# A change to a kernel

A Trainium2 kernel in raw Bass. Each change is traced through the code before it is run; then its result is given, and at the end why.

## The inputs

From the reference program:

~~~python
kernel_name = 'mk_gps_d1_gnn_r8_58dd70'
~~~

The reference program's inputs, by name, type and shape:

~~~text
x: float32 [1250, 1024]
src: int32 [40000]
dst: int32 [40000]
edge_weight: float32 [40000]
L0_gnn_W: float32 [1024, 1024]
L0_gnn_b: float32 [1024]
L0_mix_W_qkv: float32 [1024, 3072]
L0_mix_b_qkv: float32 [3072]
L0_mix_W_proj: float32 [1024, 1024]
L0_mix_b_proj: float32 [1024]
L0_ffn_router_weight: float32 [8, 1024]
L0_ffn_ff_pre_act_weight: float32 [8, 512, 1024]
L0_ffn_gate_weight: float32 [8, 512, 1024]
L0_ffn_ff_post_act_weight: float32 [8, 1024, 512]
~~~

## The kernel

This version passes the check below. Parts that the changes do not touch are left out, as marked.

~~~python
from contextlib import ExitStack, contextmanager
import concourse.bass as bass
from concourse import mybir
F32 = mybir.dt.float32
FR = mybir.dt.float32r
BF16 = mybir.dt.bfloat16
I32 = mybir.dt.int32
ALU = mybir.AluOpType
ACT = mybir.ActivationFunctionType
X = mybir.AxisListType.X
T = 1250
TT = 125
NT = T // TT
D = 1024
HC = D // 128
SC = 512
NG = 8
HG = 2
PAIRS = 4
KVW = 129
AW = 130
QCUT = [0, 418, 834, 1250]
UNITS = 2 * NT + 3 * PAIRS
NE = 40000
EC = NE // TT
BC = 8
EB = BC * TT
NBLK = EC // BC
BPG = NBLK // HG
NB = NT * NT
CHUNK = 128
NCH = -(-((NE + NB * (CHUNK - 1)) // CHUNK) // 4) * 4
BW = 129
MAGIC = 1.5 * 2.0**23
NX = 8
DFF = 512
FC = DFF // 128
CAP = 391
CAPR = CAP + 1
CA = CAPR // 4
EPS = 1.1920929e-07
LNEPS = 1e-05
class Count:
    def __init__(self, engine, sem):
        self.engine, self.sem, self.n = engine, sem, 0
    def then(self, instruction):
        instruction.then_inc(self.sem, 1)
        self.n = self.n + 1
        self.engine.wait_ge(self.sem, self.n)
    @contextmanager
    def loop(self, it, times, per):
        start = self.n
        self.n = start + it * per
        self.used = 0
        before = self.n
        inner = Body(self, before, per)
        yield inner
        assert inner.k == per, f"the body raises its semaphore {inner.k} times"
        self.n = start + times * per
class Body:
    def __init__(self, count, base, per):
        self.count, self.base, self.k = count, base, 0
    def then(self, instruction):
        instruction.then_inc(self.count.sem, 1)
        self.k += 1
        self.count.engine.wait_ge(self.count.sem, self.base + self.k)
def build(nc, x, edges_n, edges_c, w_c, wmain, bqkv, bg, wr_t, wpre, wgate, wpost, out, debug=None):
    with ExitStack() as ctx:
        names = [0]
        def at(off, shape, dt, name):
            t = nc.alloc_sbuf_tensor_at(name, shape, dt, offset=BASE + off)
            size = 4 if dt != BF16 else 2
            for n in shape[1:]:
                size *= n
            assert BASE + off + size <= nc.sbuf_usable_end, (name, BASE + off + size - nc.sbuf_usable_end)
            return t
        def sem(name):
            return ctx.enter_context(nc.semaphore(name))
        def dram(name, shape, dt=F32):
            return nc.dram_tensor(name, shape, dt).ap()
        BASE = -(-nc.sbuf_base // 32) * 32
        A = 0
        SL = A + 81920
        RAW = SL + 32768
        WR = RAW + 16384
        RR = WR + NB * BW * 4 + 16
        RR = -(-RR // 32) * 32
        xt_hi = at(A, [128, HC, T], FR, "xt_hi")
        xt_lo = at(A + 40000, [128, HC, T], FR, "xt_lo")
        s0_hi = at(SL, [128, 8, SC], FR, "s0_hi")
        s0_lo = at(SL + 16384, [128, 8, SC], FR, "s0_lo")
# ... lines 92 to 116 left out
        adj = at(WR, [TT, NB * BW], F32, "adj")
# ... lines 118 to 123 left out
        def take(nbytes):
            nonlocal o
            r = o
            o += -(-nbytes // 32) * 32
            return r
# ... lines 129 to 131 left out
        iota = at(take(500), [128, TT], F32, "iota")
# ... lines 133 to 135 left out
        offs = at(take(NCH * 4), [1, NCH], I32, "offs")
        stats = at(take(48), [TT, 2, 6], F32, "stats")
        mv = at(take(8), [TT, 2], F32, "mv")
        rstd = at(take(8), [TT, 2], F32, "rstd")
# ... lines 140 to 145 left out
        carry = at(take(4), [NB, 1], F32, "carry")
        zt = at(take(32), [TT, 2, 2, 2], F32, "zt")
        pw = at(take(4), [1, 1], F32, "pw")
        CST = o
        br = at(take(4000), [NB, 2, EB], BF16, "br")
        oht = at(take(2000), [NB, EB], BF16, "oht")
        sm = at(take(4000), [NB, EB], F32, "sm")
        RECO = o
        rec = at(take(EC * 16), [TT, EC, 4], F32, "rec")
        pk = at(take(64), [TT, 2, BC], F32, "pk")
        idx = at(take(64), [TT, 2, BC], I32, "idx")
        rs = at(take(256), [TT, 2, BC, 4], F32, "rs")
        t_b = at(take(4096), [128, 2, SC], F32, "t_b")
        e_b = at(take(4096), [128, 2, SC], F32, "e_b")
        rl = at(CST, [128, NCH, 4], F32, "rl")
        ohs = at(RECO, [128, 2, 128], F32, "ohs")
        ohd = at(RECO + 1024, [128, 2, 128], F32, "ohd")
        mvt = at(RECO + 2048, [128, 2, 128], F32, "mvt")
        y_hi = at(A, [TT, NT, D], FR, "y_hi")
        y_lo = at(A + 40960, [TT, NT, D], FR, "y_lo")
        yraw = at(RAW, [TT, 4, D], F32, "yraw")
        w_hi = at(CST, [TT, NT, TT], FR, "w_hi")
        w_lo = at(CST + 5024, [TT, NT, TT], FR, "w_lo")
        bgb = at(SL, [TT, D], F32, "bgb")
        xt2 = at(SL + 4096, [TT, 2, D], F32, "xt2")
        at2 = at(SL + 12288, [TT, 2, D], F32, "at2")
        gt2 = at(SL + 20480, [TT, 2, D], F32, "gt2")
# ... lines 173 to 176 left out
        MW = TT * NT * (NT + 1) // 2
# ... lines 178 to 199 left out
        P = ctx.enter_context(nc.psum_tensor("P", [128, 8, 512], F32))
        bkt_d = dram("bkt_d", [NE], BF16)
        hist_d = dram("hist_d", [NB])
        rec_d = dram("rec_d", [128 * NCH, 4])
# ... lines 204 to 213 left out
        act_step = sem("act_step")
# ... lines 215 to 231 left out
        w_used = sem("w_used")
        bias_in = sem("bias_in")
        bias_free = sem("bias_free")
        proj = sem("proj")
# ... lines 236 to 245 left out
        br_in = [sem(f"br_in{i}") for i in range(2)]
        br_free = sem("br_free")
        sm_ok = sem("sm_ok")
        rs_ok = sem("rs_ok")
        scat = [sem(f"scat{i}") for i in range(2)]
        ein_zero = sem("ein_zero")
        g_evac = sem("g_evac")
        y_st = [sem(f"y_st{i}") for i in range(2)]
        rl_in = sem("rl_in")
        oh_ok = sem("oh_ok")
        mv_ok = sem("mv_ok")
        oh_free = sem("oh_free")
        acc_free = sem("acc_free")
        ch_mm = sem("ch_mm")
        nrm_ok = sem("nrm_ok")
        nrm_sq = sem("nrm_sq")
        nsc_ok = sem("nsc_ok")
        y_in = [sem(f"y_in{i}") for i in range(4)]
        yh_ok = sem("yh_ok")
        yl_ok = sem("yl_ok")
        wh_ok = sem("wh_ok")
        wl_ok = sem("wl_ok")
# ... lines 268 to 311 left out
        MOE = 8 * NG
# ... lines 313 to 326 left out
        def _(sp):
            def load_group(g, first=False):
                for p in range(4):
                    if not first:
                        sp.wait_ge(lo_ok, g * 8 + 2 * p - 6)
                    sp.dma_start(raw[:, 2 * p:2 * p + 2, :], wm_v[:, g, 2 * p:2 * p + 2, :]).then_inc(raw_in[p], 16)
# ... lines 333 to 342 left out
                for j in range(PAIRS):
                    sp.wait_ge(at_evac, cg * 20 + 5 * j + 6)
                    sp.dma_start(attn_v[:, :, cg * PAIRS + j, :], sa[:, j % 2, :, :]).then_inc(sa_st[j % 2], 16)
            load_group(7)
            for g in range(2):
                with sp.Fori(0, NT // 2) as it:
                    for c in range(2):
                        sp.wait_ge(g_evac, it * 2 + (g * NT + c + 1))
                        sp.dma_start(y_v[:, it * 2 + c, g, :], t_b[0:TT, c, :]).then_inc(y_st[c], 16)
            for c in range(2):
                sp.wait_ge(scat[c], 16 + 16 * BC * NBLK // 2)
            sp.wait_ge(rs_ok, NBLK)
            sp.dma_start(rl[:, :, :], rec_d.rearrange("(p k) f -> p k f", p=128)).then_inc(rl_in, 16)
            sp.wait_ge(g_evac, 2 * NT)
            sp.dma_start(bgb[:, :], bg.partition_broadcast(TT)).then_inc(bg_in, 16)
            for c in range(2):
                sp.wait_ge(y_st[c], 16 * NT)
                sp.wait_ge(sa_st[c], 64)
            for j in range(NT):
                if j >= 4:
                    sp.wait_ge(yl_ok, j - 3)
                sp.dma_start(yraw[:, j % 4, :], yt_v[:, j, :]).then_inc(y_in[j % 4], 16)
# ... lines 365 to 386 left out
            def load_moe(e, k, src):
                for p in range(4):
                    sp.wait_ge(lo_ok, e * 24 + (MOE + 8 * k + 2 * p - 6))
                    sp.dma_start(raw[:, 2 * p:2 * p + 2, :], src[:, 2 * p:2 * p + 2, :]).then_inc(raw_in[p], 16)
# ... lines 391 to 421 left out
        def _(act):
# ... lines 423 to 427 left out
            def split_hi(g, dst, first=False, src=None):
                for s in range(8):
                    act.wait_ge(raw_in[s // 2], g * 16 + 16)
                    if not first:
                        act.wait_ge(w_used, g * 8 + (s - 7))
                    act.copy(dst[:, s, :], raw[:, s, :]).then_inc(hi_ok, 1)
            split_hi(0, s0_hi, first=True)
            with act.Fori(0, NT // 2) as it:
                for c in range(2):
                    act.wait_ge(var_ok, it * 2 + (c + 1))
                    act.activation(rstd[:, 0:1], rstd[:, 1:2], ACT.Sqrt).then_inc(std_ok, 1)
                    act.wait_ge(tr_done, it * 2 + (c + 1))
                    act.copy(xt_hi[:, :, bass.ds(it * 250 + c * TT, TT)].rearrange("p (b h) t -> p b h t", b=2),
# ... lines 441 to 447 left out
            def load_rows(cg, b):
                act.wait_ge(br_free, cg * BPG + (b + 1))
                act.dma_start(br[:, b % 2, :],
                              bkt_d[bass.ds(cg * (BPG * EB) + b * EB, EB)].partition_broadcast(NB)).then_inc(br_in[b % 2], 16)
            with act.Fori(0, HG) as cg:
                act.wait_ge(bias_free, cg + 1)
                for k in range(2):
                    act.dma_start(bkv[:, k, :], bqkv[bass.ds(cg * SC + (k + 1) * D, SC)].partition_broadcast(TT)).then_inc(bias_in, 16)
                act.dma_start(bq[:, :], bqkv[bass.ds(cg * SC, SC)].rearrange("(j p) -> p j", p=128),
                              allow_slow_non_contiguous=True).then_inc(bias_in, 16)
                for i in range(NT):
                    act.wait_ge(kv_evac, cg * 20 + (i + 1))
                    if i >= 2:
                        act.wait_ge(phik_ok, cg * NT + (i - 1))
                    act.activation(e_b[0:TT, i % 2, :], t_b[0:TT, i % 2, :], ACT.Exp).then_inc(act_step, 1)
                    act.activation(t_b[0:TT, i % 2, :], t_b[0:TT, i % 2, :], ACT.Relu).then_inc(er, 1)
                    if i == NT - 2:
                        split_hi(cg * 3 + 1, s0_hi)
# ... lines 466 to 473 left out
                for q in range(3 * PAIRS):
                    j, n = q // 3, QCUT[q % 3 + 1] - QCUT[q % 3]
                    if q == 3 * PAIRS - 1:
                        split_hi(cg * 3 + 3, s0_hi)
                    act.wait_ge(proj, cg * UNITS + (2 * NT + q + 1))
                    if q >= 2:
                        act.wait_ge(phiq_ok, cg * 12 + (q - 1))
                    act.activation(e_b[:, q % 2, 0:n], P[:, q % 4, 0:n], ACT.Exp, bias=bq[:, j:j + 1]).then_inc(act_step, 1)
                    act.activation(t_b[:, q % 2, 0:n], P[:, q % 4, 0:n], ACT.Relu, bias=bq[:, j:j + 1]).then_inc(q_evac, 1)
                    if q + 9 < BPG:
                        load_rows(cg, q + 9)
            act.wait_ge(phiq_ok, 24)
            for g in range(2):
                for i in range(NT):
                    n = g * NT + i
                    act.wait_ge(proj, HG * UNITS + n + 1)
                    if n >= 2:
                        act.wait_ge(y_st[i % 2], 16 * (n // 2))
                    act.copy(t_b[0:TT, i % 2, :], P[0:TT, n % 4, :]).then_inc(g_evac, 1)
                    if g == 0 and i == NT - 2:
                        split_hi(7, s0_hi)
            zv = ein_d.rearrange("(p r) (h n) -> p (r h) n", p=128 - 16, h=2)
            act.dma_start(zv, zero[0:112, None, :].broadcast_to([112, NX * CAPR // 112 * 2, SC])).then_inc(ein_zero, 16)
            act.wait_ge(rl_in, 16)
            with act.Fori(0, NCH // 2) as it:
                for c in range(2):
                    act.wait_ge(oh_ok, it * 2 + (c + 1))
                    act.activation(mvt[:, c, 0:TT], ohd[:, c, 0:TT], ACT.Copy, scale=rl[:, bass.ds(it * 2 + c, 1), 2]).then_inc(act_step, 1)
                    act.copy(mvt[:, c, TT:TT + 2], rl[:, bass.ds(it * 2 + c, 1), 2:4].rearrange("p a b -> p (a b)")).then_inc(mv_ok, 1)
            act.wait_ge(nrm_ok, 1)
            act.activation(nrm[:, :, :], nrm[:, :, :], ACT.Sqrt).then_inc(nrm_sq, 1)
            act.wait_ge(nsc_ok, 1)
            act.wait_ge(w_used, 8 * NG)
            for j in range(NT):
                act.wait_ge(y_in[j % 4], 16 * (j // 4 + 1))
                act.activation(y_hi[:, j, :], yraw[:, j % 4, :], ACT.Copy, scale=nsc[:, 0, j:j + 1]).then_inc(yh_ok, 1)
            def adj_hi(i, h):
                act.copy(w_hi[:, 5 * h:5 * h + 5, :],
                         adj[:, bass.ds(i * (NT * BW) + h * (5 * BW), 5 * BW)].rearrange("p (j c) -> p j c", c=BW)[:, :, 0:TT]).then_inc(wh_ok, 1)
            for h in range(2):
                adj_hi(0, h)
            with act.Fori(0, NT) as i:
                act.wait_ge(var2, i + 1)
                act.activation(rstd[:, 0:1], rstd[:, 1:2], ACT.Sqrt).then_inc(std2, 1)
            with act.Fori(0, NT // 2) as it:
                for c in range(2):
                    act.wait_ge(tr2, it * 2 + (c + 1))
                    act.copy(h2t[:, c, :, :].rearrange("p (b h) t -> p b (h t)", b=2), P[:, 2 * c:2 * c + 2, 0:500]).then_inc(h2t_ok, 1)
            act.wait_ge(dmax_ok, 1)
            act.activation(small["pr"][:, :, :], small["pr"][:, :, :], ACT.Exp).then_inc(exp_ok, 1)
# ... lines 524 to 528 left out
            def split_moe(e, k, dst):
                for s in range(8):
                    act.wait_ge(raw_in[s // 2], e * 48 + 16 * (NG + k + 1))
                    if k == 0:
                        act.wait_ge(w_used, e * 24 + (MOE - 24 + s + 1 + 0))
                    else:
                        act.wait_ge(w_used, e * 24 + (MOE - 24 + 8 * k + s + 1))
                    act.copy(dst[:, s, :], raw[:, s, :]).then_inc(hi_ok, 1)
            def ex_split_hi(e1):
                for h in range(HC):
                    act.wait_ge(etr, e1 * 8 + (h + 1))
                    act.copy(ex_hi[:, h, :], P[:, h % 2, 0:CAPR]).then_inc(exh, 1)
            act.wait_ge(lg_evac, NT)
            act.wait_ge(vb_mm, NT)
# ... lines 543 to 548 left out
            def swiglu(e):
                for m in range(FC):
                    act.wait_ge(pg_mm, e * FC + (m + 1))
                    if m >= 2:
                        act.wait_ge(gf_ok, e * FC + (m - 1))
                    act.activation(sg[:, m % 2, :], P[:, 4 + m % 2, 0:CAPR], ACT.Silu).then_inc(sg_ok, 1)
                    act.wait_ge(gf_ok, e * FC + (m + 1))
                    act.copy(g_hi[:, m, :], gf[:, m % 2, :]).then_inc(gh_ok, 1)
            def results(e):
                for u in range(0, 8, 2):
                    act.wait_ge(dn_mm, e * 8 + (u + 1))
                    act.wait_ge(eo_st[u % 4], e * 32 + 16 * (u // 4))
                    act.copy(eo[:, u % 4, :], P[0:CA, 6 + u % 2, :]).then_inc(eo_ok, 1)
            with act.Fori(0, NX - 1) as e:
                swiglu(e)
# ... lines 564 to 570 left out
        def _(pool):
# ... lines 572 to 578 left out
            nc.gpsimd.iota(iota[:, :], [[1, TT]], base=0, channel_multiplier=0,
                           allow_small_or_imprecise_dtypes=True).then_inc(const_ok, 1)
            nc.gpsimd.iota(iotap[:, :], [[1, 1]], base=0, channel_multiplier=1,
                           allow_small_or_imprecise_dtypes=True).then_inc(const_ok, 1)
            nc.gpsimd.iota(iotak[:, :], [[1, NCH]], base=0, channel_multiplier=0,
                           allow_small_or_imprecise_dtypes=True).then_inc(const_ok, 1)
            nc.gpsimd.affine_select(out=upper[:, :], in_=ones[0:NB, 0:NB], compare_op=ALU.is_ge, fill=0.0, base=0,
                                    pattern=[[1, NB]], channel_multiplier=-1).then_inc(const_ok, 1)
            nc.gpsimd.affine_select(out=lower[:, :], in_=ones[0:TT, 0:TT], compare_op=ALU.is_ge, fill=0.0, base=-1,
                                    pattern=[[-1, TT]], channel_multiplier=1).then_inc(const_ok, 1)
# ... lines 589 to 591 left out
            nc.gpsimd.affine_select(out=mask80[:, :, :], in_=mask80[:, :, :], compare_op=ALU.is_ge, fill=0.0, base=9,
                                    pattern=[[10, 8], [0, 10]], channel_multiplier=-1).then_inc(const_ok, 1)
            pool.wait_ge(const_ok, 1)
            rz = rec_d.rearrange("(p k) f -> p (k f)", p=128).rearrange("p (r n) -> p r n", r=4)
            for c in range(2):
                pool.dma_start(rz[:, 2 * c:2 * c + 2, :],
                               zero[:, None, 0:NCH].broadcast_to([128, 2, NCH])).then_inc(scat[c], 16)
            for c in range(2):
                pool.wait_ge(scat[c], 16)
            with pool.Fori(0, NBLK // 2) as it:
                for c in range(2):
                    pool.wait_ge(rs_ok, it * 2 + (c + 1))
                    pool.wait_ge(pool_step, it * 2 + (steps.n + c))
                    nc.gpsimd.tensor_tensor(pw[:, :], ones[0:1, 0:1], ones[0:1, 0:1], ALU.add).then_inc(pool_step, 1)
                    for k in range(BC):
                        pool.indirect_dma_start(out=rec_d, out_offset=bass.IndirectOffsetOnAxis(ap=idx[:, c, k:k + 1], axis=0),
                                                in_=rs[:, c, k, :], in_offset=None, bounds_check=128 * NCH - 1,
                                                oob_is_err=True).then_inc(scat[c], 16)
            with pool.Fori(0, NT // 2) as it:
                for c in range(2):
                    pool.wait_ge(res_in[c], it * 32 + 32)
                    nc.gpsimd.tensor_tensor(xt2[:, c, :], xt2[:, c, :], at2[:, c, :], ALU.add).then_inc(res_ok, 1)
            pool.wait_ge(x2_ok, NT)
            nc.gpsimd.iota(io8[:, :], [[1, NX]], base=-NX, channel_multiplier=0,
                           allow_small_or_imprecise_dtypes=True).then_inc(const_ok, 1)
            nc.gpsimd.iota(io392[:, :], [[CAPR, NX]], base=0, channel_multiplier=0,
                           allow_small_or_imprecise_dtypes=True).then_inc(const_ok, 1)
            nc.gpsimd.iota(small["left"][:, :], [[-TT, NT]], base=T - 1, channel_multiplier=-1,
                           allow_small_or_imprecise_dtypes=True).then_inc(const_ok, 1)
            pool.wait_ge(ein_zero, 16)
            pool.wait_ge(sidx_ok, 1)
            pool.wait_ge(h2_in, 16)
            for i in range(NT):
                for k in range(2):
                    pool.indirect_dma_start(out=ein_d, out_offset=bass.IndirectOffsetOnAxis(ap=sidx[:, k, i:i + 1], axis=0),
                                            in_=h2a[:, i, :], in_offset=None, bounds_check=NX * CAPR - 1,
                                            oob_is_err=False).then_inc(ein_st, 16)
            pool.wait_ge(dn_mm, NX * 8)
            for c in range(4):
                pool.wait_ge(eo_st[c], 16 * 2 * NX)
            for i in range(NT):
                if i >= 2:
                    pool.wait_ge(o_ok, i - 1)
                for k, dst in ((0, r1t), (1, r2t)):
                    pool.indirect_dma_start(out=dst[:, i % 2, :], out_offset=None, in_=eo_d,
                                            in_offset=bass.IndirectOffsetOnAxis(ap=gidx[:, k, i:i + 1], axis=0),
                                            bounds_check=NX * CAPR - 1, oob_is_err=True).then_inc(g1_in[i % 2], 16)
        @block.vector
        def _(dve):
            v = nc.vector
            steps = Count(dve, dve_step)
            def floor_div(dst, src, by, add=0.0):
                steps.then(v.tensor_scalar(dst, src, 1.0 / by, add / by - 0.498, ALU.mult, ALU.add))
                steps.then(v.tensor_scalar(dst, dst, MAGIC, MAGIC, ALU.add, ALU.subtract))
# ... lines 646 to 660 left out
            def split_lo(g, hi, lo):
                for s in range(8):
                    dve.wait_ge(hi_ok, g * 8 + (s + 1))
                    v.tensor_tensor(lo[:, s, :], raw[:, s, :], hi[:, s, :].bitcast(F32), ALU.subtract).then_inc(lo_ok, 1)
            def normalize(st, src, dst, var, std, n):
                for h in range(2):
                    ins = v.bn_stats(stats[:, h, :], src[:, h * SC:(h + 1) * SC])
                st.then(ins)
                v.memset(rstd[:, 0:1], 0.0)
                st.then(v.bn_aggr(mv[:, :], stats[:, :, :]))
                v.tensor_scalar(rstd[:, 1:2], mv[:, 1:2], LNEPS, None, ALU.add).then_inc(var, 1)
                dve.wait_ge(std, n)
                st.then(v.reciprocal(rstd[:, 0:1], rstd[:, 0:1]))
                return v.tensor_scalar(dst, src, mv[:, 0:1], rstd[:, 0:1], ALU.subtract, ALU.mult)
# ... lines 675 to 706 left out
            def places(cg, b, st):
                dve.wait_ge(br_in[b % 2], cg * (8 * BPG) + 16 * (b // 2 + 1))
                v.tensor_scalar(oht[:, :], br[:, b % 2, :], iotap[0:NB, 0:1], None, ALU.is_equal).then_inc(br_free, 1)
                dve.wait_ge(br_free, cg * BPG + (b + 3))
                dve.wait_ge(graph_mm, cg * BPG + (GM0 + b))
                st.then(v.tensor_tensor_scan(sm[:, :], oht[:, :], oht[:, :], carry[:, 0:1], ALU.add, ALU.max))
                st.then(v.tensor_copy(carry[:, :], sm[:, EB - 1:EB]))
                v.scalar_tensor_tensor(out=sm[:, :], in0=sm[:, :], scalar=base1[:, 0:1], in1=oht[:, :],
                                       op0=ALU.add, op1=ALU.mult).then_inc(sm_ok, 1)
            def records(cg, b, st):
                c = b % 2
                dve.wait_ge(graph_mm, cg * BPG + (GM0 + b + 1))
                pos = P[0:TT, 7, 256:256 + BC]
                st.then(v.tensor_scalar(pk[:, 0, :], pos, 1.0 / CHUNK, -0.498, ALU.mult, ALU.add))
                st.then(v.tensor_scalar(pk[:, 0, :], pk[:, 0, :], MAGIC, MAGIC, ALU.add, ALU.subtract))
                st.then(v.scalar_tensor_tensor(out=pk[:, 1, :], in0=pk[:, 0, :], scalar=-float(CHUNK), in1=pos,
                                               op0=ALU.mult, op1=ALU.add))
                dve.wait_ge(scat[c], cg * (8 * BPG * BC) + (16 + 16 * BC * (b // 2)))
                st.then(v.scalar_tensor_tensor(out=idx[:, c, :], in0=pk[:, 1, :], scalar=float(NCH), in1=pk[:, 0, :],
                                               op0=ALU.mult, op1=ALU.add))
                v.tensor_copy(rs[:, c, :, :], rec[:, bass.ds(cg * (BPG * BC) + b * BC, BC), :]).then_inc(rs_ok, 1)
# ... lines 728 to 742 left out
            with dve.Fori(0, HG) as cg, steps.loop(cg, HG, 2 * BPG + 4 * BPG + 2 * 20) as st:
                dve.wait_ge(bias_in, cg * 48 + 48)
                for i in range(NT):
# ... lines 746 to 749 left out
                    if i >= 1:
                        dve.wait_ge(er, cg * NT + i)
                        v.scalar_tensor_tensor(out=phik[:, i - 1, :], in0=e_b[0:TT, (i - 1) % 2, :], scalar=1.0,
                                               in1=t_b[0:TT, (i - 1) % 2, :], op0=ALU.min, op1=ALU.add).then_inc(phik_ok, 1)
                    if i == NT - 2:
                        split_lo(cg * 3 + 1, s0_hi, s0_lo)
                for i in range(NT):
                    dve.wait_ge(proj, cg * UNITS + (NT + i + 1))
                    if i >= 2:
                        dve.wait_ge(kv_mm, cg * NT + (i - 1))
                    v.tensor_tensor(vt[:, i % 2, :, 0:128], P[0:TT, (NT + i) % 4, :].rearrange("p (j c) -> p j c", j=PAIRS),
                                    bkv[:, 1, :].rearrange("p (j c) -> p j c", j=PAIRS), ALU.add).then_inc(kv_evac, 1)
                    if i == 0:
                        dve.wait_ge(er, cg * NT + NT)
                        v.scalar_tensor_tensor(out=phik[:, NT - 1, :], in0=e_b[0:TT, (NT - 1) % 2, :], scalar=1.0,
                                               in1=t_b[0:TT, (NT - 1) % 2, :], op0=ALU.min, op1=ALU.add).then_inc(phik_ok, 1)
                    if i >= 2:
                        if i >= 3:
# ... lines 768 to 789 left out
                    records(cg, q + 7, st)
                    places(cg, q + 8, st)
                    if q % 3 == 0 and j >= 1:
                        attention(cg, j - 1, st)
                records(cg, BPG - 1, st)
                attention(cg, PAIRS - 1, st)
                for c in range(2):
                    dve.wait_ge(sa_st[c], cg * 32 + 32)
                v.memset(mv[:, :], 0.0).then_inc(bias_free, 1)
            split_lo(7, s0_hi, s0_lo)
            step = NB * BW // 4
            for k in range(4):
                v.memset(adj[:, k * step:(k + 1) * step], 0.0)
            v.memset(rstd[:, 0:1], 0.0).then_inc(oh_free, 2)
            v.memset(rstd[:, 1:2], 0.0).then_inc(acc_free, 2)
            dve.wait_ge(acc_free, 2)
            dve.wait_ge(rl_in, 16)
            with dve.Fori(0, NCH // 2) as it:
                for c in range(2):
                    dve.wait_ge(oh_free, it * 2 + (c + 1))
                    v.tensor_scalar(ohs[:, c, 0:TT], iota[:, :], rl[:, bass.ds(it * 2 + c, 1), 0], None, ALU.is_equal)
                    v.tensor_scalar(ohd[:, c, 0:TT], iota[:, :], rl[:, bass.ds(it * 2 + c, 1), 1], None, ALU.is_equal).then_inc(oh_ok, 1)
                for c in range(2):
                    off = dve.value_load(offs[0:1, bass.ds(it * 2 + c, 1)], min_val=0, max_val=(NB - 1) * BW)
                    dve.wait_ge(ch_mm, it * 2 + (c + 1))
                    dve.wait_ge(acc_free, it * 2 + (c + 2))
                    blk = adj[:, bass.ds(off, BW)]
                    v.tensor_tensor(blk, blk, P[0:TT, 4 + c, 0:BW], ALU.add).then_inc(acc_free, 1)
            dve.wait_ge(acc_free, NCH + 2)
            a4 = adj[:, :].rearrange("p (d s c) -> p d s c", d=NT, s=NT)
            v.tensor_reduce(nrm[:, 0, :], a4[:, :, :, TT].rearrange("p d s -> p s d"), X, ALU.add)
            v.tensor_reduce(nrm[:, 1, :], a4[:, :, :, TT + 1].rearrange("p d s -> p s d"), X, ALU.add)
            v.tensor_reduce(nrm[:, 2, :], a4[:, :, :, TT + 2], X, ALU.add)
            steps.then(v.tensor_reduce(nrm[:, 3, :], a4[:, :, :, TT + 3], X, ALU.add))
            for k in range(4):
                ins = v.tensor_scalar(nrm[:, k, :], nrm[:, k, :], 1.0 if k % 2 else 1e-30, None, ALU.max)
            ins.then_inc(nrm_ok, 1)
            dve.wait_ge(nrm_sq, 1)
# ... lines 828 to 835 left out
            def adj_lo(i, h, k):
                dve.wait_ge(wh_ok, k)
                v.tensor_tensor(w_lo[:, 5 * h:5 * h + 5, :],
                                adj[:, bass.ds(i * (NT * BW) + h * (5 * BW), 5 * BW)].rearrange("p (j c) -> p j c", c=BW)[:, :, 0:TT],
                                w_hi[:, 5 * h:5 * h + 5, :].bitcast(F32), ALU.subtract).then_inc(wl_ok, 1)
            for h in range(2):
                adj_lo(0, h, h + 1)
            def adj_hi_dve(i, h, k):
                dve.wait_ge(wh_free, k)
                v.tensor_copy(w_hi[:, 5 * h:5 * h + 5, :],
                              adj[:, bass.ds(i * (NT * BW) + h * (5 * BW), 5 * BW)].rearrange("p (j c) -> p j c", c=BW)[:, :, 0:TT]).then_inc(wh_ok, 1)
            dve.wait_ge(bg_in, 16)
            def residual(i, c, n_res, st):
                dve.wait_ge(agg_mm, n_res)
                st.then(v.scalar_tensor_tensor(out=gt2[:, c, :], in0=P[0:TT, 2 * c:2 * c + 2, :].rearrange("p b n -> p (b n)"),
                                               scalar=nsc[:, 1, bass.ds(i, 1)], in1=bgb[:, :], op0=ALU.mult, op1=ALU.add))
                dve.wait_ge(res_ok, n_res)
                v.scalar_tensor_tensor(out=xt2[:, c, :], in0=gt2[:, c, :], scalar=0.0, in1=xt2[:, c, :],
                                       op0=ALU.max, op1=ALU.add).then_inc(x2_ok, 1)
                dve.wait_ge(x2_ok, n_res)
                normalize(st, xt2[:, c, :], at2[:, c, :], var2, std2, n_res).then_inc(h2_ok, 1)
# ... lines 857 to 873 left out
            def per_token(a):
                return a[:, :, None].broadcast_to([TT, NT, NX])
            def per_expert(a):
                return a[:, None, :].broadcast_to([TT, NT, NX])
# ... lines 878 to 956 left out
            def ex_split_lo(e1):
                for h in range(HC):
                    dve.wait_ge(exh, e1 * 8 + (h + 1))
                    v.tensor_tensor(ex_lo[:, h, :], P[:, h % 2, 0:CAPR], ex_hi[:, h, :].bitcast(F32), ALU.subtract).then_inc(exl, 1)
            def moe_lo(e, k, hi, lo):
                for q in range(8):
                    dve.wait_ge(hi_ok, e * 24 + (MOE + 8 * k + q + 1))
                    v.tensor_tensor(lo[:, q, :], raw[:, q, :], hi[:, q, :].bitcast(F32), ALU.subtract).then_inc(lo_ok, 1)
            def swiglu(e, st):
                for m in range(FC):
                    dve.wait_ge(sg_ok, e * FC + (m + 1))
                    v.tensor_tensor(gf[:, m % 2, :], sg[:, m % 2, :], P[:, 2 + m % 2, 0:CAPR], ALU.mult).then_inc(gf_ok, 1)
                    dve.wait_ge(gh_ok, e * FC + (m + 1))
                    v.tensor_tensor(g_lo[:, m, :], gf[:, m % 2, :], g_hi[:, m, :].bitcast(F32), ALU.subtract).then_inc(gl_ok, 1)
            def results(e):
                for u in range(8):
                    dve.wait_ge(dn_mm, e * 8 + (u + 1))
                    if u >= 4:
                        dve.wait_ge(eo_st[u % 4], e * 32 + 16)
                    v.tensor_copy(eo[:, u % 4, :], P[0:CA, 6 + u % 2, :]).then_inc(eo_ok, 1)
                for c in range(4):
                    dve.wait_ge(eo_st[c], e * 32 + 32)
# ... lines 979 to 1002 left out
        def _(pe):
            mm = nc.tensor.matmul
            def three(out, lh, ll, rh, rl_, first, last):
                mm(out, lh, rh, start=first, stop=False)
                mm(out, lh, rl_, start=False, stop=False)
                return mm(out, ll, rh, start=False, stop=last)
# ... lines 1009 to 1029 left out
            def positions(cg, b):
                pe.wait_ge(sm_ok, cg * BPG + (b + 1))
                for c in range(BC):
                    ins = mm(P[0:TT, 7, 256 + c:257 + c], sm[:, c * TT:(c + 1) * TT], ones[0:NB, 0:1], start=True, stop=True)
                ins.then_inc(graph_mm, 1)
            def row_tile(out, i, g, first, last):
                for s in range(8):
                    if first:
                        pe.wait_ge(lo_ok, g * 8 + (s + 1))
                    ins = three(out, xt_hi[:, s, i * TT:(i + 1) * TT], xt_lo[:, s, i * TT:(i + 1) * TT],
                                s0_hi[:, s, :], s0_lo[:, s, :], s == 0, s == 7)
                    if last and s < 7:
                        ins.then_inc(w_used, 1)
                return ins
            def kv_tile(cg, i):
                pe.wait_ge(kv_evac, cg * 20 + (NT + i + 1))
                pe.wait_ge(phik_ok, cg * NT + (i + 1))
                if i == 0:
                    pe.wait_ge(at_evac, cg * 20 + 1)
                for j in range(PAIRS):
                    ins = mm(P[:, 4 + j // 2, (j % 2) * KVW:(j % 2 + 1) * KVW], phik[:, i, j * 128:(j + 1) * 128],
                             vt[:, i % 2, j, :], start=(i == 0 and j % 2 == 0), stop=(i == NT - 1), skip_group_check=True)
                ins.then_inc(kv_mm, 1)
            def attend(cg, j):
                pe.wait_ge(phiq_ok, cg * 12 + 3 * (j + 1))
                if j == 0:
                    pe.wait_ge(kvblk_ok, cg * 8 + 8)
                for gg in range(5):
                    u = 5 * j + gg
                    if u >= 2:
                        pe.wait_ge(at_evac, cg * 20 + u)
                    for t in range(2):
                        i = 2 * gg + t
                        ins = mm(P[0:TT, 4 + u % 2, t * AW:(t + 1) * AW], phiq[:, j % 2, i * TT:(i + 1) * TT],
                                 kvblk[:, j, :], start=True, stop=True)
                    ins.then_inc(at_mm, 1)
            with pe.Fori(0, HG) as cg:
                for i in range(NT):
                    if i >= 4:
                        pe.wait_ge(kv_evac, cg * 20 + (i - 3))
                    ins = row_tile(P[0:TT, i % 4, :], i, cg * 3, i == 0, i == NT - 1)
                    ins.then_inc(proj, 1)
                    if i == NT - 1:
                        pe.wait_ge(proj, cg * UNITS + (i + 1))
                        pe.nop().then_inc(w_used, 1)
                for i in range(NT):
                    pe.wait_ge(kv_evac, cg * 20 + (NT + i - 3))
                    ins = row_tile(P[0:TT, (NT + i) % 4, :], i, cg * 3 + 1, i == 0, i == NT - 1)
                    ins.then_inc(proj, 1)
                    if i == NT - 1:
                        pe.wait_ge(proj, cg * UNITS + (NT + i + 1))
                        pe.nop().then_inc(w_used, 1)
                    if i >= 1:
                        kv_tile(cg, i - 1)
# ... lines 1084 to 1086 left out
                for q in range(3 * PAIRS):
# ... lines 1088 to 1093 left out
                    for s in range(8):
# ... lines 1095 to 1098 left out
                        if q == 3 * PAIRS - 1 and s < 7:
                            ins.then_inc(w_used, 1)
                    ins.then_inc(proj, 1)
                    if q == 3 * PAIRS - 1:
                        pe.wait_ge(proj, cg * UNITS + UNITS)
                        pe.nop().then_inc(w_used, 1)
                    positions(cg, q + 7)
                    if q % 3 == 0 and j >= 1:
                        attend(cg, j - 1)
                positions(cg, BPG - 1)
                attend(cg, PAIRS - 1)
            for g in range(2):
                for i in range(NT):
                    n = g * NT + i
                    if n >= 4:
                        pe.wait_ge(g_evac, n - 3)
                    ins = row_tile(P[0:TT, n % 4, :], i, 6 + g, i == 0, i == NT - 1)
                    ins.then_inc(proj, 1)
                    if i == NT - 1:
                        pe.wait_ge(proj, HG * UNITS + n + 1)
                        pe.nop().then_inc(w_used, 1)
            with pe.Fori(0, NCH // 2) as it:
                for c in range(2):
                    pe.wait_ge(mv_ok, it * 2 + (c + 1))
                    pe.wait_ge(acc_free, it * 2 + (c + 1))
                    mm(P[0:TT, 4 + c, 0:TT + 2], ohs[:, c, 0:TT], mvt[:, c, 0:TT + 2], start=True, stop=True)
                    mm(P[0:TT, 4 + c, TT + 2:TT + 4], ohd[:, c, 0:TT], mvt[:, c, TT:TT + 2], start=True, stop=True).then_inc(ch_mm, 1)
                    pe.wait_ge(ch_mm, it * 2 + (c + 1))
                    pe.nop().then_inc(oh_free, 1)
            def aggregate(c, it, h0):
                for j in range(NT):
                    pe.wait_ge(yl_ok, j + 1)
                    if j % 5 == 0:
                        pe.wait_ge(wl_ok, it * 4 + (2 * c + j // 5 + 1))
                    for h in range(2):
                        ins = three(P[0:TT, 2 * c + h, :], w_hi[:, j, :], w_lo[:, j, :], y_hi[:, j, h * SC:(h + 1) * SC],
                                    y_lo[:, j, h * SC:(h + 1) * SC], j == 0, j == NT - 1)
                    if j == 4:
                        ins.then_inc(wh_free, 1)
                ins.then_inc(agg_mm, 1)
            pe.wait_ge(g_evac, 2 * NT)
            with pe.Fori(0, NT // 2) as it:
                for c in range(2):
# ... lines 1142 to 1144 left out
                    pe.wait_ge(agg_mm, it * 2 + (c + 1))
                    pe.nop().then_inc(wh_free, 1)
                    pe.wait_ge(x2_ok, it * 2 + c) if False else None
            pe.wait_ge(x2_ok, NT)
# ... lines 1149 to 1179 left out
            def transposes(e1):
                pe.wait_ge(rows_in, e1 * 16 + 16)
                for h in range(HC):
                    if h >= 2:
                        pe.wait_ge(exl, e1 * 8 + (h - 1))
                    for a in range(4):
                        ins = nc.tensor.transpose(P[:, h % 2, a * CA:(a + 1) * CA], rows[:, a, h * 128:(h + 1) * 128], ident[0:CA, 0:CA])
                    ins.then_inc(etr, 1)
# ... lines 1188 to 1227 left out
def kernel(x, src, dst, edge_weight, L0_gnn_W, L0_gnn_b, L0_mix_W_qkv, L0_mix_b_qkv, L0_mix_W_proj, L0_mix_b_proj,
# ... lines 1229 to 1254 left out
    args = [nc.dram_tensor(k, a.shape, mybir.dt.from_np(a.dtype), kind="ExternalInput").ap() for k, a in arrays.items()]
    out = nc.dram_tensor("out", [T, D], F32, kind="ExternalOutput").ap()
# ... lines 1257 to 1260 left out
~~~

## The check

Each version is built for the chip and then run in the instruction-level simulator with its race detector on. The run must end, and the outputs must be finite and agree with the reference within bounds. A version can fail by a data race, a semaphore race, a deadlock, NaN or inf, wrong values, a read of memory that it has not written, or a refusal by the build. The simulator fills memory that was never written with NaN and refuses most reads of bytes that still belong to an earlier tile.

## Change 1, to the kernel above

~~~diff
--- before.py
+++ after.py
@@ -29,7 +29,11 @@
 BPG = NBLK // HG
 NB = NT * NT
 CHUNK = 128
-NCH = -(-((NE + NB * (CHUNK - 1)) // CHUNK) // 4) * 4
+CG = 4
+NCH = -(-((NE + NB * (CHUNK - 1)) // CHUNK) // 8) * 8
+NGR = NCH // CG
+GT0 = 3
+GL = (NGR - 2) // (2 * NT - GT0) // 2
 BW = 129
 MAGIC = 1.5 * 2.0**23
 NX = 8
@@ -152,15 +156,18 @@
         sm = at(take(4000), [NB, EB], F32, "sm")
         RECO = o
         rec = at(take(EC * 16), [TT, EC, 4], F32, "rec")
+        PKO = o
         pk = at(take(64), [TT, 2, BC], F32, "pk")
         idx = at(take(64), [TT, 2, BC], I32, "idx")
         rs = at(take(256), [TT, 2, BC, 4], F32, "rs")
         t_b = at(take(4096), [128, 2, SC], F32, "t_b")
+        EBO = o
         e_b = at(take(4096), [128, 2, SC], F32, "e_b")
         rl = at(CST, [128, NCH, 4], F32, "rl")
-        ohs = at(RECO, [128, 2, 128], F32, "ohs")
-        ohd = at(RECO + 1024, [128, 2, 128], F32, "ohd")
-        mvt = at(RECO + 2048, [128, 2, 128], F32, "mvt")
+        ohd = at(CST + 6656, [128, 2, CG, 128], F32, "ohd")
+        ohs = at(CST + 10752, [128, 2, CG, 128], F32, "ohs")
+        assert NCH * 16 <= 6656 and CST + 14848 <= PKO
+        mvt = at(EBO, [128, 2, CG, 128], F32, "mvt")
         y_hi = at(A, [TT, NT, D], FR, "y_hi")
         y_lo = at(A + 40960, [TT, NT, D], FR, "y_lo")
         yraw = at(RAW, [TT, 4, D], F32, "yraw")
@@ -252,10 +259,10 @@
         g_evac = sem("g_evac")
         y_st = [sem(f"y_st{i}") for i in range(2)]
         rl_in = sem("rl_in")
-        oh_ok = sem("oh_ok")
+        ohd_ok = sem("ohd_ok")
+        ohs_ok = sem("ohs_ok")
         mv_ok = sem("mv_ok")
-        oh_free = sem("oh_free")
-        acc_free = sem("acc_free")
+        adj_sum = sem("adj_sum")
         ch_mm = sem("ch_mm")
         nrm_ok = sem("nrm_ok")
         nrm_sq = sem("nrm_sq")
@@ -349,10 +356,6 @@
                     for c in range(2):
                         sp.wait_ge(g_evac, it * 2 + (g * NT + c + 1))
                         sp.dma_start(y_v[:, it * 2 + c, g, :], t_b[0:TT, c, :]).then_inc(y_st[c], 16)
-            for c in range(2):
-                sp.wait_ge(scat[c], 16 + 16 * BC * NBLK // 2)
-            sp.wait_ge(rs_ok, NBLK)
-            sp.dma_start(rl[:, :, :], rec_d.rearrange("(p k) f -> p k f", p=128)).then_inc(rl_in, 16)
             sp.wait_ge(g_evac, 2 * NT)
             sp.dma_start(bgb[:, :], bg.partition_broadcast(TT)).then_inc(bg_in, 16)
             for c in range(2):
@@ -482,24 +485,29 @@
                     act.activation(t_b[:, q % 2, 0:n], P[:, q % 4, 0:n], ACT.Relu, bias=bq[:, j:j + 1]).then_inc(q_evac, 1)
                     if q + 9 < BPG:
                         load_rows(cg, q + 9)
+            def weighted(p, n):
+                act.wait_ge(ohd_ok, n + 1)
+                act.copy(mvt[:, p, :, TT:TT + 2], rl[:, bass.ds(n * CG, CG), 2:4]).then_inc(act_step, 1)
+                for c in range(CG):
+                    act.activation(mvt[:, p, c, 0:TT], ohd[:, p, c, 0:TT], ACT.Copy,
+                                   scale=rl[:, bass.ds(n * CG + c, 1), 2]).then_inc(mv_ok, 1)
             act.wait_ge(phiq_ok, 24)
-            for g in range(2):
-                for i in range(NT):
-                    n = g * NT + i
-                    act.wait_ge(proj, HG * UNITS + n + 1)
-                    if n >= 2:
-                        act.wait_ge(y_st[i % 2], 16 * (n // 2))
-                    act.copy(t_b[0:TT, i % 2, :], P[0:TT, n % 4, :]).then_inc(g_evac, 1)
-                    if g == 0 and i == NT - 2:
-                        split_hi(7, s0_hi)
+            for n in range(2 * NT):
+                act.wait_ge(proj, HG * UNITS + n + 1)
+                if n >= 2:
+                    act.wait_ge(y_st[n % 2], 16 * (n // 2))
+                act.copy(t_b[0:TT, n % 2, :], P[0:TT, n % 4, :]).then_inc(g_evac, 1)
+                if n == NT - 2:
+                    split_hi(7, s0_hi)
+                if n == GT0 - 1:
+                    for p in range(2):
+                        weighted(p, p)
+                if n >= GT0:
+                    with act.Fori(0, GL) as it:
+                        for p in range(2):
+                            weighted(p, it * 2 + (2 * GL * (n - GT0) + 2 + p))
             zv = ein_d.rearrange("(p r) (h n) -> p (r h) n", p=128 - 16, h=2)
             act.dma_start(zv, zero[0:112, None, :].broadcast_to([112, NX * CAPR // 112 * 2, SC])).then_inc(ein_zero, 16)
-            act.wait_ge(rl_in, 16)
-            with act.Fori(0, NCH // 2) as it:
-                for c in range(2):
-                    act.wait_ge(oh_ok, it * 2 + (c + 1))
-                    act.activation(mvt[:, c, 0:TT], ohd[:, c, 0:TT], ACT.Copy, scale=rl[:, bass.ds(it * 2 + c, 1), 2]).then_inc(act_step, 1)
-                    act.copy(mvt[:, c, TT:TT + 2], rl[:, bass.ds(it * 2 + c, 1), 2:4].rearrange("p a b -> p (a b)")).then_inc(mv_ok, 1)
             act.wait_ge(nrm_ok, 1)
             act.activation(nrm[:, :, :], nrm[:, :, :], ACT.Sqrt).then_inc(nrm_sq, 1)
             act.wait_ge(nsc_ok, 1)
@@ -607,6 +615,9 @@
                         pool.indirect_dma_start(out=rec_d, out_offset=bass.IndirectOffsetOnAxis(ap=idx[:, c, k:k + 1], axis=0),
                                                 in_=rs[:, c, k, :], in_offset=None, bounds_check=128 * NCH - 1,
                                                 oob_is_err=True).then_inc(scat[c], 16)
+            for c in range(2):
+                pool.wait_ge(scat[c], 16 + 16 * BC * NBLK // 2)
+            pool.dma_start(rl[:, :, :], rec_d.rearrange("(p k) f -> p k f", p=128)).then_inc(rl_in, 16)
             with pool.Fori(0, NT // 2) as it:
                 for c in range(2):
                     pool.wait_ge(res_in[c], it * 32 + 32)
@@ -796,26 +807,35 @@
                 for c in range(2):
                     dve.wait_ge(sa_st[c], cg * 32 + 32)
                 v.memset(mv[:, :], 0.0).then_inc(bias_free, 1)
-            split_lo(7, s0_hi, s0_lo)
             step = NB * BW // 4
             for k in range(4):
                 v.memset(adj[:, k * step:(k + 1) * step], 0.0)
-            v.memset(rstd[:, 0:1], 0.0).then_inc(oh_free, 2)
-            v.memset(rstd[:, 1:2], 0.0).then_inc(acc_free, 2)
-            dve.wait_ge(acc_free, 2)
+            v.memset(rstd[:, 0:1], 0.0).then_inc(adj_sum, 2 * CG)
             dve.wait_ge(rl_in, 16)
-            with dve.Fori(0, NCH // 2) as it:
-                for c in range(2):
-                    dve.wait_ge(oh_free, it * 2 + (c + 1))
-                    v.tensor_scalar(ohs[:, c, 0:TT], iota[:, :], rl[:, bass.ds(it * 2 + c, 1), 0], None, ALU.is_equal)
-                    v.tensor_scalar(ohd[:, c, 0:TT], iota[:, :], rl[:, bass.ds(it * 2 + c, 1), 1], None, ALU.is_equal).then_inc(oh_ok, 1)
-                for c in range(2):
-                    off = dve.value_load(offs[0:1, bass.ds(it * 2 + c, 1)], min_val=0, max_val=(NB - 1) * BW)
-                    dve.wait_ge(ch_mm, it * 2 + (c + 1))
-                    dve.wait_ge(acc_free, it * 2 + (c + 2))
-                    blk = adj[:, bass.ds(off, BW)]
-                    v.tensor_tensor(blk, blk, P[0:TT, 4 + c, 0:BW], ALU.add).then_inc(acc_free, 1)
-            dve.wait_ge(acc_free, NCH + 2)
+            def one_hots(p, n):
+                for a, oh, done in ((1, ohd, ohd_ok), (0, ohs, ohs_ok)):
+                    v.tensor_tensor(oh[:, p, :, 0:TT], iota[:, None, :].broadcast_to([128, CG, TT]),
+                                    rl[:, bass.ds(n * CG, CG), a:a + 1].broadcast_to([128, CG, TT]), ALU.is_equal).then_inc(done, 1)
+            def add_blocks(p, n):
+                _, offs4 = nc.values_load_multi_w_load_instructions(offs[0:1, bass.ds(n * CG, CG)], engines=[dve.engine], min_val=0, max_val=(NB - 1) * BW)
+                dve.wait_ge(ch_mm, n + 1)
+                for c in range(CG):
+                    blk = adj[:, bass.ds(offs4[c], BW)]
+                    dve.wait_ge(adj_sum, n * CG + (2 * CG + c))
+                    v.tensor_tensor(blk, blk, P[0:TT, 4 + 2 * p + c // 2, (c % 2) * BW:(c % 2 + 1) * BW], ALU.add).then_inc(adj_sum, 1)
+            for p in range(2):
+                one_hots(p, p)
+            for k in range(2 * NT - GT0):
+                if k + GT0 == NT - 1:
+                    split_lo(7, s0_hi, s0_lo)
+                with dve.Fori(0, GL) as it:
+                    for p in range(2):
+                        n = it * 2 + (2 * GL * k + p)
+                        add_blocks(p, n)
+                        one_hots(p, n + 2)
+            for p in range(2):
+                add_blocks(p, NGR - 2 + p)
+            dve.wait_ge(adj_sum, NCH + 2 * CG)
             a4 = adj[:, :].rearrange("p (d s c) -> p d s c", d=NT, s=NT)
             v.tensor_reduce(nrm[:, 0, :], a4[:, :, :, TT].rearrange("p d s -> p s d"), X, ALU.add)
             v.tensor_reduce(nrm[:, 1, :], a4[:, :, :, TT + 1].rearrange("p d s -> p s d"), X, ALU.add)
@@ -1107,24 +1127,30 @@
                         attend(cg, j - 1)
                 positions(cg, BPG - 1)
                 attend(cg, PAIRS - 1)
-            for g in range(2):
-                for i in range(NT):
-                    n = g * NT + i
-                    if n >= 4:
-                        pe.wait_ge(g_evac, n - 3)
-                    ins = row_tile(P[0:TT, n % 4, :], i, 6 + g, i == 0, i == NT - 1)
-                    ins.then_inc(proj, 1)
-                    if i == NT - 1:
-                        pe.wait_ge(proj, HG * UNITS + n + 1)
-                        pe.nop().then_inc(w_used, 1)
-            with pe.Fori(0, NCH // 2) as it:
-                for c in range(2):
-                    pe.wait_ge(mv_ok, it * 2 + (c + 1))
-                    pe.wait_ge(acc_free, it * 2 + (c + 1))
-                    mm(P[0:TT, 4 + c, 0:TT + 2], ohs[:, c, 0:TT], mvt[:, c, 0:TT + 2], start=True, stop=True)
-                    mm(P[0:TT, 4 + c, TT + 2:TT + 4], ohd[:, c, 0:TT], mvt[:, c, TT:TT + 2], start=True, stop=True).then_inc(ch_mm, 1)
-                    pe.wait_ge(ch_mm, it * 2 + (c + 1))
-                    pe.nop().then_inc(oh_free, 1)
+            def chunk_group(p, n):
+                pe.wait_ge(ohs_ok, n + 1)
+                pe.wait_ge(adj_sum, n * CG + CG)
+                for c in range(CG):
+                    pe.wait_ge(mv_ok, n * CG + (c + 1))
+                    b, a = 4 + 2 * p + c // 2, (c % 2) * BW
+                    mm(P[0:TT, b, a:a + TT + 2], ohs[:, p, c, 0:TT], mvt[:, p, c, 0:TT + 2], start=True, stop=True)
+                    ins = mm(P[0:TT, b, a + TT + 2:a + BW], ohd[:, p, c, 0:TT], mvt[:, p, c, TT:TT + 2], start=True, stop=True)
+                ins.then_inc(ch_mm, 1)
+            for n in range(2 * NT):
+                g, i = n // NT, n % NT
+                if n >= 4:
+                    pe.wait_ge(g_evac, n - 3)
+                ins = row_tile(P[0:TT, n % 4, :], i, 6 + g, i == 0, i == NT - 1)
+                ins.then_inc(proj, 1)
+                if i == NT - 1:
+                    pe.wait_ge(proj, HG * UNITS + n + 1)
+                    pe.nop().then_inc(w_used, 1)
+                if n >= GT0:
+                    with pe.Fori(0, GL) as it:
+                        for p in range(2):
+                            chunk_group(p, it * 2 + (2 * GL * (n - GT0) + p))
+            for p in range(2):
+                chunk_group(p, NGR - 2 + p)
             def aggregate(c, it, h0):
                 for j in range(NT):
                     pe.wait_ge(yl_ok, j + 1)
~~~

### Trace

1. The diff, hunk by hunk.
- Constants: CG = 4, NCH rounded up to 8, and new NGR, GT0, GL.
- SBUF: `ohd`, `ohs` move to CST+6656 and CST+10752 with a group dimension. `mvt` moves onto `e_b` at EBO. Marks PKO and EBO are added.
- Semaphores: `oh_ok`, `oh_free`, `acc_free` go; `ohd_ok`, `ohs_ok`, `adj_sum` come.
- SP: the `rl` load is removed along with its `scat` and `rs_ok` waits. Pool gets the load with the `scat` waits.
- ACT: `weighted(p, n)` is interleaved with the 20 evacuations, with `split_hi(7, s0_hi)` at n == NT - 2.
- DVE: memsets of `adj` precede `split_lo(7)`; `one_hots` and `add_blocks` work per group; `split_lo` sits at k + GT0 == NT - 1.
- PE: `chunk_group` is interleaved after tiles n >= 3, using PSUM banks 4 to 7.

2. Constants. NE + NB*127 = 52700, and 52700 // 128 = 411. Rounding up to 8 gives NCH = 416 (412 before). NGR = 104. GL = 102 // 17 // 2 = 3. The 17 interleaved rounds handle 6 groups each, which is 102 groups; the tail `NGR - 2 + p` handles 102 and 103. The counts match.

3. SBUF layout. `rl` takes 416*16 = 6656 bytes, and each one-hot buffer takes 2*4*128*4 = 4096, ending at CST+14848. `br` 4000, `oht` 2016, `sm` 4000 and `rec` 5120 put PKO at CST+15136. Both asserts hold. `mvt` is 4096 bytes, the size of `e_b`. Growth elsewhere is tens of bytes per NCH-sized row.

4. Does Pool's `rl` load overwrite live `br`, `oht` or `sm`? Pool waits 16 + 16*8*20 = 2576 on each `scat`. Those scatters followed `rs_ok`, which DVE raised after waiting `graph_mm` for the last `positions`. So PE has read `sm`, and DVE has used `br` and `oht`. The full DMA counts also order the `rec_d` writes before the read. Closed by `pool.wait_ge(scat[c], 16 + 16 * BC * NBLK // 2)`.

5. Does the earlier `adj` memset hit attention buffers still in use? Their placement is left out. DVE reaches the memsets after `attention(cg, PAIRS - 1, st)` and both `sa_st` waits, which cover its own work and the stores. Attention's body is left out, so only that much is shown. `adj_sum` rises to 8 after the memsets, and the first add waits 0*4 + 8, so the zeroed block is complete.

6. PSUM reuse. `chunk_group(0, 2)` waits `adj_sum` 12, which is 8 plus the four adds of group 0. So banks 4 and 5 have been read. Group 1 uses banks 6 and 7, and the row tiles use banks 0 to 3. Columns within a bank run 0..128 and 129..257, under 512. Every matmul has start and stop, so clearing has_written bits loses no partial sum. No collision here.

7. One-hot and `mvt` reuse. `one_hots(p, n + 2)` follows `add_blocks(p, n)`, which waits `ch_mm` n+1. PE had waited all four `mv_ok` of group n before that, so both PE and ACT have read `ohd`. `weighted(p, n+2)` waits `ohd_ok` n+3, behind the same `ch_mm`. The first `mvt` write waits `ohd_ok` 1, after DVE's uses of `e_b`. These close.

8. Operand shapes. `rl[..., a:a + 1].broadcast_to([128, CG, TT])` matches `iota` broadcast to [128, 4, 125], and both are in SBUF from partition 0. The ACT copy is [128, 4, 2] into columns 125..126. The matmul output is 127 columns, then 2.

9. First rounds, by program order. ACT at n = 2 makes groups 0 and 1; at n = 3 it makes 2..7. PE after tile 3 consumes 0..5. DVE round k = 0 adds 0..5 and prepares 2..7. ACT needs `proj` only for tile 3 before making 2..7, and PE has issued that tile. These rounds advance.

10. Middle rounds. At n = 7, ACT makes 6*4+2 = 26 through 31, and PE consumes 24..29. After ACT's n = 7 loop, `mv_ok` totals 32*4 = 128.

11. Round n = 8 on ACT. It waits proj for tile 8, copies it out, then meets `if n == NT - 2: split_hi(7, s0_hi)` before its `weighted` loop. Inside is `act.wait_ge(w_used, g * 8 + (s - 7))`, which for g = 7, s = 0 is 49. What is `w_used` then? Each of weight groups 0..5 contributes 7 plus one nop, giving 48. The next increments come from `row_tile(..., 6 + g, i == 0, i == NT - 1)` with i == 9, that is tile n = 9. The later ACT wait on `8 * NG` agrees with eight per weight group. So ACT stops until PE runs tile 9.

12. Round n = 8 on PE. After tile 8 it runs `chunk_group(p, it * 2 + (2 * GL * (n - GT0) + p))`, groups 30..35, before tile 9. Groups 30 and 31 were made by ACT at n = 7. Group 32 waits `mv_ok` 32*4 + 1 = 129, while the count is 128. Groups 32..37 come from ACT's `weighted` loop at n = 8, which lies behind `split_hi(7)`.

13. Is there another source? `mv_ok` is raised only in `weighted`. `w_used` is raised only by PE, and PE cannot skip group 32. Every queue runs its waits in program order. Hence ACT waits for tile 9 on PE, and PE waits for group 32 from ACT: a closed cycle. The previous code had no chunk work between tiles 8 and 9, so the same `split_hi` position was satisfiable there.

14. DVE in this round: k = 5 has prepared 32 and 33 after adding 30 and 31, then waits `ch_mm` 33 for group 32. Its `split_lo(7)` lies at k = 6, behind this. It does not break the cycle.

15. Remaining places. SP's `yraw` loads follow `g_evac` 20, which implies tile 19 and so `lo_ok` for group 7; `raw` is free by then. The `values_load_multi_w_load_instructions` call is unfamiliar but has bounds matching the old load. No earlier fault was found.

16. Weighing: buffers, banks and counts close, but the ACT/PE cycle at n = 8 does not depend on timing. It arises before any output is written. The forecast is a hang, with ACT held at `w_used` 49 and PE at `mv_ok` 129.

Verdict before the run: it deadlocks (chance of passing: 3 in 100).

### Result

The version deadlocked.

~~~text
DeadlockException: Deadlock detected!
simulate(): machine quiescent with 16 timeline(s) still parked — deadlock:
  Core 0: ACT waits for PE, PE waits for ACT.
  The program has branches, so an instruction said to be still to come may never run.
  Core 0: ACT is stuck at I-1859 (TensorCopy, kernel.py:436): w_used (Sem126) is 48 and must be >= 49. PE I-12054 (Matmult, kernel.py:1028) would add 1, but comes 27 instructions after I-12008, where PE is stuck; 49 more instructions would add to it.
  Core 0: PE is stuck at I-12008 (Matmult, kernel.py:1136): mv_ok (Sem155) is 128 and must be >= 129. ACT I-1904 (Activation, kernel.py:492) would add 1, but comes 20 instructions after I-1859, where ACT is stuck; 95 more instructions would add to it.
  Core 0: PL is stuck at I-3704 (TensorTensor, kernel.py:624): res_in0 (Sem173) is 0 and must be >= 32. SP I-440 (DMACopy, kernel.py:369) would add 16, but comes 27 instructions after I-14632, where SP is stuck; 3 more instructions would add to it.
  Core
~~~

## Trying a fix

Steps 11 to 13 found this: ACT at I-1859 has `w_used` 48 and needs 49 from tile 9, while PE at I-12008 has `mv_ok` 128 and needs 129 for group 32. The n = 8 chunk loop must precede `split_hi(7, s0_hi)`.

~~~diff
--- before.py
+++ after.py
@@ -498,6 +498,4 @@
                     act.wait_ge(y_st[n % 2], 16 * (n // 2))
                 act.copy(t_b[0:TT, n % 2, :], P[0:TT, n % 4, :]).then_inc(g_evac, 1)
-                if n == NT - 2:
-                    split_hi(7, s0_hi)
                 if n == GT0 - 1:
                     for p in range(2):
@@ -507,4 +505,6 @@
                         for p in range(2):
                             weighted(p, it * 2 + (2 * GL * (n - GT0) + 2 + p))
+                if n == NT - 2:
+                    split_hi(7, s0_hi)
             zv = ein_d.rearrange("(p r) (h n) -> p (r h) n", p=128 - 16, h=2)
             act.dma_start(zv, zero[0:112, None, :].broadcast_to([112, NX * CAPR // 112 * 2, SC])).then_inc(ein_zero, 16)
~~~

ACT now makes groups 32 to 37 before `split_hi(7, s0_hi)`. PE finishes groups 30 to 35, runs tile 9 and raises `w_used` to 56. DVE finishes k = 5 before needing `hi_ok` 57, so `split_lo` and tile 10 can follow. No count or buffer changes. The remaining risk is a race or wrong value after n = 8, previously hidden, especially around left-out placements. Chance of passing: 84 in 100.

The patched version passed the check.

The pass confirms that the patch cures the cycle without a new wait; it was not run on a chip. ACT gives up starting `split_hi(7, s0_hi)` before its round 8 chunk work. The first text's "must precede" is too strong: the code shows another place, with PE running tile 9 before the chunk loop of n = 8. The two hunks are one move and were tested only together.

## Why change 1 failed

The rule comes from the code: an engine cannot reach an increment while a wait before it in its own stream is unmet, so two engines that each wait for an increment behind the other's wait never go on. The kernel before the change kept the same split position safely, because no chunk work stood between tiles 8 and 9. A chip would hang too (not run), since the Trainium skill's page on debugging hangs lists unsatisfiable semaphore waits as a cause.

The trace in hindsight. The forecast before the first run was right, and deciding steps 11 to 13 hold. The deadlock shows that nothing earlier in the run stopped the machine. The pass of the patched version settles for the simulator the doubts of steps 5 and 15, about attention's left-out body and the unfamiliar multi-load call. Step 5 rested partly on left-out lines, and said so. The forecast of the try held as well: no race or wrong value appeared after n = 8.

To carry over. When work that needs another engine's product is placed ahead of an increment for which that engine waits, recheck every existing wait in the producer's stream: list, for each round, which groups the producer has made before that wait, and which groups the consumer needs before it can raise the awaited semaphore.
